# A change to a kernel

A Trainium2 kernel in raw Bass. Each change is traced through the code before it is run; then its result is given, and at the end why.

## The inputs

From the reference program:

~~~python
kernel_name = 'mk_sandwich_d1_jaxref_r4_3f0395'
_drawn_inputs = setup_inputs
def setup_inputs(seed: int=0):
    np.random.seed(seed)
    _w = jnp.asarray
    def _L0_attn_setup():
        import jax, jax.numpy as jnp
        import numpy as np
        D_MODEL = 256
        N_HEADS = 16
        D_HEAD = D_MODEL // N_HEADS
        SCALE = 1.0 / np.sqrt(D_HEAD).astype(np.float32)
        def _feature_map(x):
            return jax.nn.elu(x) + 1.0
        key = jax.random.key(seed)
        ks = jax.random.split(key, 7)
        b, s = (4, 512)
        w = 1.0 / np.sqrt(D_MODEL).astype(np.float32)
        return {'x': jax.random.normal(ks[0], (b, s, D_MODEL), dtype=jnp.float32), 'Wq': jax.random.normal(ks[1], (D_MODEL, D_MODEL), dtype=jnp.float32) * w, 'Wk': jax.random.normal(ks[2], (D_MODEL, D_MODEL), dtype=jnp.float32) * w, 'Wv': jax.random.normal(ks[3], (D_MODEL, D_MODEL), dtype=jnp.float32) * w, 'Wo': jax.random.normal(ks[4], (D_MODEL, D_MODEL), dtype=jnp.float32) * w, 'Wg': jax.random.normal(ks[5], (N_HEADS, D_MODEL), dtype=jnp.float32) * w, 'bg': jax.random.normal(ks[6], (N_HEADS,), dtype=jnp.float32) * 0.02}
    _L0_attn_in = _L0_attn_setup()
    def _L0_ffn_setup():
        import jax, jax.numpy as jnp
        import numpy as np
        EXPERTS = 8
        TOP_K = 2
        def swiglu(x, w1, w2, w3):
            h = x @ w1
            return h * jax.nn.sigmoid(h) * (x @ w2) @ w3
        key = jax.random.key(seed)
        ks = jax.random.split(key, 9)
        B, S, D = (4, 512, 256)
        H = 2 * D
        s = 0.02
        x = jax.random.normal(ks[0], (B, S, D), dtype=jnp.float32)
        gate_w = jax.random.normal(ks[1], (D, EXPERTS), dtype=jnp.float32) * s
        ew1 = jax.random.normal(ks[2], (EXPERTS, D, H), dtype=jnp.float32) * s
        ew2 = jax.random.normal(ks[3], (EXPERTS, D, H), dtype=jnp.float32) * s
        ew3 = jax.random.normal(ks[4], (EXPERTS, H, D), dtype=jnp.float32) * s
        sw1 = jax.random.normal(ks[5], (D, H), dtype=jnp.float32) * s
        sw2 = jax.random.normal(ks[6], (D, H), dtype=jnp.float32) * s
        sw3 = jax.random.normal(ks[7], (H, D), dtype=jnp.float32) * s
        return {'x': x, 'gate_w': gate_w, 'ew1': ew1, 'ew2': ew2, 'ew3': ew3, 'sw1': sw1, 'sw2': sw2, 'sw3': sw3}
    _L0_ffn_in = _L0_ffn_setup()
    _d = {'L0_attn_x': _L0_attn_in['x'], 'L0_attn_Wq': _L0_attn_in['Wq'], 'L0_attn_Wk': _L0_attn_in['Wk'], 'L0_attn_Wv': _L0_attn_in['Wv'], 'L0_attn_Wo': _L0_attn_in['Wo'], 'L0_attn_Wg': _L0_attn_in['Wg'], 'L0_attn_bg': _L0_attn_in['bg'], 'L0_ffn_gate_w': _L0_ffn_in['gate_w'], 'L0_ffn_ew1': _L0_ffn_in['ew1'], 'L0_ffn_ew2': _L0_ffn_in['ew2'], 'L0_ffn_ew3': _L0_ffn_in['ew3'], 'L0_ffn_sw1': _L0_ffn_in['sw1'], 'L0_ffn_sw2': _L0_ffn_in['sw2'], 'L0_ffn_sw3': _L0_ffn_in['sw3']}
    _x0 = _d['L0_attn_x']
    _d['L0_attn_x'] = jax.random.normal(jax.random.fold_in(jax.random.key(seed), 1), (2, 2048, 256), dtype=_x0.dtype)
    del _x0
    return _d
def setup_inputs(seed=0):
    import zlib
    import numpy as np
    out = dict(_drawn_inputs(seed))
    spreads = {}
    factors = {'L0_attn_bg': 2.829}
    for name, (base, spread) in spreads.items():
        noise = np.random.default_rng([zlib.crc32(name.encode()), seed]).standard_normal(out[name].shape)
        drawn = base * np.exp(spread * noise) if base else spread * noise
        out[name] = jnp.asarray(drawn.astype(out[name].dtype))
    for name, factor in factors.items():
        out[name] = (out[name] * factor).astype(out[name].dtype)
    return out
~~~

## The kernel

This version passes the check below. Parts that the changes do not touch are left out, as marked.

~~~python
from contextlib import ExitStack
import concourse.bass as bass
from concourse import mybir
ALU = mybir.AluOpType
ACT = mybir.ActivationFunctionType
F32 = mybir.dt.float32
F16 = mybir.dt.float16
BF16 = mybir.dt.bfloat16
U32 = mybir.dt.uint32
I32 = mybir.dt.int32
AX_X = mybir.AxisListType.X
RMAX = bass.bass_isa.ReduceOp.max
EPS = 1e-5
def sandwich_kernel(nc, x, Wq, Wk, Wv, Wo, Wg, bg, gate_w, ew1, ew2, ew3, sw1, sw2, sw3, out):
    P = 128
    B, SEQ, D = x.shape
# ... lines 17 to 22 left out
    C = SEQ // P
    TOK = B * SEQ
    E = gate_w.shape[1]
# ... lines 26 to 28 left out
    NE = E + 1
    HEAD = 2
    GROUPS = ((0, 2), (2, 4), (4, 9))
    TS = 64
    NU = P // TS
    HP = GH // 2
    MW = KC * H
    CAP = TOK + P
    ZERO = E * CAP
    ROWS = ZERO + 2 * P
    ST = TOK // P
    PAIRS, SINGLES, SLOTS = 31, 9, 32
    RT = 2 * PAIRS + SINGLES
# ... lines 42 to 48 stand in the diff
    ctx = ExitStack()
    with ctx:
# ... lines 51 to 54 left out
        xs_d = nc.dram_tensor("xs_scratch", [ROWS, DX], F32).ap()
# ... lines 56 to 58 left out
        bank = [ctx.enter_context(nc.psum_tensor(f"bank{n}", [P, 512], F32)) for n in range(8)]
        W = sb("W", [P, NE, 3, MW])
        W16 = W[:].rearrange("p e m n -> p (e m n)").bitcast(F16).rearrange(
# ... lines 62 to 65 left out
        wpart2 = sb("wpart2", [P, NE - HEAD, 3])
        w_scale = sb("w_scale", [P, 3, NE])
# ... lines 68 to 72 left out
        total = sb("total", [P, E])
        pad_row = sb("pad_row", [P, E], U32)
        zrow = sb("zrow", [P, DX])
# ... lines 76 to 88 left out
        late = W[:, HEAD:NE].rearrange("p e m n -> p (e m n)")
# ... lines 90 to 96 left out
        BATCH = 4
        NB = BATCH * B
# ... lines 99 to 116 left out
        ones = sa("ones", [P, P], BF16)
# ... lines 118 to 131 left out
        wtmp_b = [sa(f"wtmp_b{n}", [P, MW]) for n in range(2)]
# ... lines 133 to 151 left out
        before = sa("before", [P, E, NB + 1], BF16)
# ... lines 153 to 162 left out
        pA, pY, pU, X0, X1, X2 = bank[0:2], bank[2:4], bank[4], bank[5], bank[6], bank[7]
# ... lines 164 to 169 left out
        S = {n: sem(n) for n in names}
# ... lines 171 to 180 left out
        g_loaded = [[sem(f"g_loaded{n}_{w}") for w in range(2)] for n in range(2)]
        s_total = sem("s_total")
        s_counted = sem("s_counted")
        s_pad = sem("s_pad_rows")
        s_padded = sem("s_padded")
# ... lines 186 to 188 left out
        s_scale = sem("s_scale")
# ... lines 190 to 192 left out
        experts_split = sem("experts_split")
        w_scaled, w_high, w_low = sem("w_scaled"), sem("w_high"), sem("w_low")
        x_by_step = x.rearrange("b (c p) d -> c p b d", p=P)
        zero_rows = sem("zero_rows")
        def settle(eng):
            eng.nop(nofuse=True)
# ... lines 199 to 209 left out
        BIG = C // BATCH
# ... lines 211 to 218 left out
        def load_matrix(eng, e, m):
            src = (ew1[e - 1], ew2[e - 1], ew3[e - 1]) if e else (sw1, sw2, sw3)
            eng.dma_start(W[:, e, m, :].rearrange("p (c n) -> p c n", c=KC if m < 2 else HC),
                          src[m].rearrange("(c p) n -> p c n", p=P)).then_inc(s_w[e], 16)
        def load_experts(eng, first, end):
            for e in range(first, end):
                for m in range(3):
                    load_matrix(eng, e, m)
        def share_largest(eng, spread, n):
            first, end = GROUPS[n]
            eng.wait_ge(s_wmax, n + 1)
            eng.dma_start(largest_d[n][:, :], wmax[:, 0, first:end]).then_inc(s_wlargest, 16)
            eng.wait_ge(s_wlargest, 16 * (n + 1))
            eng.dma_start(spread[:, :, :].rearrange("p q e -> p (q e)"),
                          largest_d[n].rearrange("q e -> (q e)").unsqueeze(0).broadcast_to([P, P * (end - first)]))\
               .then_inc(s_wall, 16)
        def load_weight(eng, n):
            if n == 4:
                for g in range(GR):
                    eng.dma_start(wraw[:, 4, g, :], Wg[g * GH:(g + 1) * GH, :].unsqueeze(1).broadcast_to([GH, DH, D]))\
                       .then_inc(w_loaded[4], 16)
# ... lines 240 to 246 stand in the diff
                    need_dma(sp, [g_loaded[n][w] for n in range(2)], s - 2, NU)
                sp.dma_start(gates_d[s % 2].rearrange("u h n -> h u n"),
# ... lines 249 to 263 left out
            def store_xT(s):
                need(sp, S["xn2T_ready"], s + 1)
# ... lines 266 to 268 left out
                load_weight(sp, n)
            for g in range(GR):
# ... lines 271 to 276 stand in the diff
                if i + 2 < C:
                    need(sp, S["kT_ready"], i)
                if i + 2 > 0:
                    on(load_x, i + 2)
                if -1 <= i < HEAD - 1:
                    load_experts(sp, i + 1, i + 2)
                if i == HEAD + 1:
# ... lines 284 to 287 left out
                if i == 3:
                    sp.wait_ge(s_init, CONSTANTS)
                    for n in range(2):
                        sp.dma_start(xs_d[ZERO + n * P:ZERO + (n + 1) * P, :], zrow[:, :]).then_inc(zero_rows, 16)
                if i == C + 1:
# ... lines 293 to 299 stand in the diff
            def turn_weights():
                for j, n in enumerate(ORDER):
                    act.wait_ge(S["wT_done"], j + 1)
                    act.activation(free2(wT[:, n]), bank[n][:, :], ACT.Copy, scale=SCALE if n == 0 else 1.0)\
                       .then_inc(S["wT_ready"], 1)
            def normalise(dst, src, rs, sh, ready):
                for b in range(B):
                    act.activation(dst[:, b, :], src[b], ACT.Identity, bias=sh[:, b:b + 1], scale=rs[:, b:b + 1])\
                       .then_inc(S[ready], 1)
            def turn_xn(s):
                need(act, S["xT_done"], s + 1)
                need(act, S["v_done"], s - 1)
                act.activation(free2(xnT[s % 2][:, :, :]), X1[:, :], ACT.Copy).then_inc(S["xnT_ready"], 1)
            def gate(s):
                need(act, S["g_done"], s + 1)
                need(act, S["gz_ready"], 2 * s)
                for g in range(GR):
                    act.activation(eg[:, :, :].rearrange("p (u b g) t -> p g b u t", u=NU, b=B)[:, g],
                                   X2[:, g * B * P:(g + 1) * B * P].rearrange("p (b u t) -> p b u t", b=B, u=NU),
                                   ACT.Tanh, bias=hbg[:, g:g + 1], scale=0.5).then_inc(S["eg_ready"], 1)
            def norm_o(s):
                need(act, S["rstdo_ready"], 4 * (s + 1))
                need(act, S["x1_ready"], s)
                normalise(ln_o, [pY[b][:, 0:D] for b in range(B)], rso[s % 2], sho[s % 2], "ln_ready")
            def q_feature(s):
                need(act, S["q_done"], s + 1)
                need(act, S["ek_ready"], s)
                act.activation(rneg[:, :], X1[:, :], ACT.Relu, scale=-1.0).then_inc(S["rq_ready"], 1)
                need(act, S["rq_ready"], s + 1)
                need(act, S["qT_ready"], s)
                act.activation(ef[0][:, :], rneg[:, :], ACT.Exp, scale=-1.0).then_inc(S["eq_ready"], 1)
            def k_feature(s):
                need(act, S["k_done"], s + 1)
                need(act, S["eq_ready"], s + 1)
                act.activation(rneg[:, :], X2[:, :], ACT.Relu, scale=-1.0).then_inc(S["rk_ready"], 1)
                need(act, S["rk_ready"], s + 1)
                need(act, S["kT_ready"], s)
                act.activation(ef[1][:, :], rneg[:, :], ACT.Exp, scale=-1.0).then_inc(S["ek_ready"], 1)
            def scaled(m):
# ... lines 339 to 349 stand in the diff
                normalise(xn, [x_in[s % XIN][:, b, :] for b in range(B)], rs1[s % 2], sh1[s % 2], "xn_ready")
            def mask_q(s, half):
                need(act, S["qT_ready"], s + 1)
                need(act, S["A_done"], B * (s - 1))
                for c in (2 * half, 2 * half + 1):
                    act.activation(free3(qx[s % 2][:, c]), free3(qT[s % 2][:, :, :, :]), ACT.Copy,
                                   scale=qmask[:, c:c + 1]).then_inc(S["qx_ready"], 1)
# ... lines 357 to 361 left out
            def turn_y(s):
                need(act, S["PV_done"], B * (s + 1))
                need(act, S["o_done"], s - 1)
                for u in range(NU):
                    act.activation(yT[s % 2][:, :, u * TS:(u + 1) * TS],
                                   pY[u][:, 0:A * TS].rearrange("p (a t) -> p a t", t=TS), ACT.Copy)\
                       .then_inc(S["yT_ready"], 1)
            def values(s):
                need(act, S["v_done"], s + 1)
                need(act, S["PV_done"], B * (s - 1))
                for u in range(NU):
                    own = slice(u * TS, (u + 1) * TS)
                    act.activation(vpu[s % 2][own, u, :, :, DH:2 * DH].rearrange("p b h j -> p (b h) j"),
                                   X0[own, :].rearrange("p (a j) -> p a j", j=DH), ACT.Copy).then_inc(S["v_ready"], 1)
            def turn_xn2(s):
# ... lines 377 to 379 left out
                act.activation(free2(xn2T[:, :, :]), X1[:, :], ACT.Copy).then_inc(S["xn2T_ready"], 1)
            def share(s):
                act.wait_ge(s_dv, s + 1)
                act.activation(xn2[s % XB][:, :, D + 3], dv[:, s], ACT.Tanh, scale=0.5).then_inc(s_share, 1)
            for i in range(FIRST, LAST):
# ... lines 385 to 388 left out
                if 0 <= i - SPLIT - 1 < 3:
                    scaled(i - SPLIT - 1)
                    high(i - SPLIT - 1)
# ... lines 392 to 405 stand in the diff
                made[0] += 1
                ins.then_inc(s_init, 1)
# ... lines 408 to 411 left out
            link(pool.memset(ones[:, :], 1.0))
# ... lines 413 to 417 left out
            link(pool.affine_select(out=later[:, :], in_=ones[:, :], compare_op=ALU.is_gt, fill=0.0,
# ... lines 419 to 476 left out
            def gated_q(s):
# ... lines 478 to 480 left out
                for u in range(NU):
                    pool.tensor_tensor(qg[s % 2][:, u], qT[s % 2][:, :, :, u * TS:(u + 1) * TS]
                                       .rearrange("p g b t -> p b g t"),
                                       gam[s % 2].rearrange("p (u b g t) -> p u b g t", u=NU, b=B, g=GR)[:, u],
                                       ALU.mult).then_inc(S["qg_ready"], 1)
            def residual(s):
                need(pool, S["ln_ready"], B * (s + 1))
# ... lines 488 to 491 left out
            for i in range(FIRST, LAST):
                on(rstd_x, i)
                on(rstd_x1, i - 3)
                on(scatter, i - XB)
# ... lines 496 to 507 stand in the diff
                pe.wait_ge(w_loaded[n], 16 * (GR if n == 4 else 1))
                for k in range(KC):
# ... lines 510 to 513 left out
            def project(s, n, dst, done):
                need(pe, S["xnT_ready"], s + 1)
                for g in range(GR):
                    for k in range(KC):
                        last = mm(dst[:, g * B * P:(g + 1) * B * P], wT[:, n, k, g * P:(g + 1) * P],
                                  xnT[s % 2][:, k, :], start=(k == 0), stop=(k == KC - 1))
                last.then_inc(S[done], 1)
            def project_g(s):
                need(pe, S["kT_ready"], s)
                project(s, 4, X2, "g_done")
            def project_q(s):
                need(pe, S["xn2T_ready"], s - 2)
                project(s, 0, X1, "q_done")
# ... lines 527 to 529 left out
            def project_v(s):
# ... lines 531 to 537 left out
                last.then_inc(S["v_done"], 1)
# ... lines 539 to 612 left out
            def prefix(q):
# ... lines 614 to 616 left out
                mm(at, ones[:, :], before[:, :, 0:NB], start=False, stop=True).then_inc(S["prefix_done"], 1)
# ... lines 618 to 643 left out
            for i in range(FIRST, LAST):
# ... lines 645 to 661 left out
                on(turn_k, i - 1)
                on(project_o, i - 2)
# ... lines 664 to 671 stand in the diff
            dve.wait_ge(s_wall, 16 * (n + 1))
            at = slice(first, end)
            link(V.tensor_reduce(wmax[:, 1, at], spread[:, :, :].rearrange("p q e -> p e q"), AX_X, ALU.max))
            link(V.tensor_scalar(wmax[:, 0, at], wmax[:, 1, at], 1e-30, None, ALU.max))
            link(V.tensor_scalar(wmax[:, 1, at].bitcast(I32), wmax[:, 0, at].bitcast(I32), 0x7F800000, None,
                                 ALU.bitwise_and))
            link(V.tensor_scalar(w_scale[:, 0, at], wmax[:, 1, at], 4.0, None, ALU.mult))
# ... lines 679 to 685 stand in the diff
            V.memset(fresh[:, :, 1:NB + 1], 1.0).then_inc(s_vinit, 1)
            V.memset(fresh[:, :, 0:1], 0.0).then_inc(s_vinit, 1)
            V.memset(before[:, :, :], 0.0).then_inc(s_vinit, 1)
# ... lines 689 to 774 left out
            def k_feature(s):
# ... lines 776 to 778 left out
                V.scalar_tensor_tensor(free3(kT[s % 2][:, :, :, :]), X2[:, :], 1.0, ef[1][:, :], ALU.add, ALU.max)\
                 .then_inc(S["kT_ready"], 1)
# ... lines 781 to 792 left out
            def top(s):
                need(dve, S["gate_done"], s + 1)
                need(dve, S["top_ready"], 2 * B * s)
                V.tensor_copy(free2(lg[:, :, :]), X0[:, 0:B * E]).then_inc(S["lg_ready"], 1)
# ... lines 797 to 804 left out
                V.tensor_tensor(dv[:, s], mx[:, s, :, 1], mx[:, s, :, 0], ALU.subtract).then_inc(s_dv, 1)
            rt = chains["route"]
            def choose(q):
# ... lines 808 to 815 left out
                V.tensor_tensor(oh[:, :, :, :].rearrange("p n k e -> p (n k) e"),
                                iota8[:, :].unsqueeze(1).broadcast_to([P, NB * TOPK, E]),
                                choice_all[:, steps, :].rearrange("p c n -> p (c n)").unsqueeze(2)
                                .broadcast_to([P, NB * TOPK, E]), ALU.is_equal).then_inc(rt, 1)
                need(dve, S["prefix_done"], q)
                need(dve, S["chosen_ready"], q)
                V.tensor_copy(chosen[:, :, 0:1], before[:, :, NB:NB + 1]).then_inc(rt, 1)
# ... lines 823 to 828 left out
            def place_rows(q):
                steps = slice(q * BATCH, (q + 1) * BATCH)
                need(dve, S["prefix_done"], q + 1)
                V.tensor_tensor(slot[:, :, :], X0[:, 64:64 + NB * E].rearrange("p (e n) -> p e n", n=NB),
                                capoff[:, :].unsqueeze(2).broadcast_to([P, E, NB]), ALU.add).then_inc(S["slot_ready"], 1)
                need(dve, S["slot_ready"], q + 1)
                V.tensor_tensor(oh[:, :, :, :], oh[:, :, :, :],
                                slot[:, :, :].rearrange("p e n -> p n e").unsqueeze(2)
                                .broadcast_to([P, NB, TOPK, E]), ALU.mult).then_inc(rt, 1)
# ... lines 838 to 847 left out
            def largest(e):
                dve.wait_ge(s_w[e], 16 * 3)
                for m in range(3):
                    V.tensor_reduce(wpart[:, e, m:m + 1], W[:, e, m, :], AX_X, ALU.max,
                                    apply_absolute_value=True).then_inc(s_wpart, 1)
            def largest_of_parts():
# ... lines 854 to 862 stand in the diff
                    dve.wait_ge(s_scale, 1)
                m = i - SPLIT - 1
                if 1 <= m <= 3:
                    low(m - 1)
            for i in range(FIRST, LAST):
# ... lines 868 to 871 left out
                on(lambda s: weigh(s, 0), i - 2)
                on(masked_update, i - 2)
# ... lines 874 to 880 stand in the diff
                on_batch(place_rows, i - 4)
                on(totals, i - 1)
                on(k_feature, i - 1)
                if 1 <= i <= HEAD:
                    largest(i - 1)
# ... lines 886 to 895 stand in the diff
            V.tensor_copy(pad_row[:, :], tot[:, 1, :]).then_inc(s_pad, 1)
        phase_a.close()
# ... lines 898 to 902 left out
        spread_b = [sc(f"spread_b{n}", [P, P, b - a]) for n, (a, b) in enumerate(GROUPS[1:])]
        tb = sc("tb", [1, 3, 2 * SLOTS])
        tg = sc("tg", [1, 3, 2 * SLOTS, E])
# ... lines 906 to 959 left out
        units = shared[:EARLY] + routed + shared[EARLY:]
        NUNIT, T0 = len(units), EARLY + len(routed)
# ... lines 962 to 982 left out
        MIX0, ENDS = T0 + 3, NUNIT + 2
# ... lines 984 to 990 left out
        assert sorted(order) == list(range(C)) and not kept
        PLAIN = (C - 2, C - 1)
        x1_of = {k: xt[k % 2][:, :, 0:D] for k in PLAIN}
        def from_bank(c):
            return order[c] > EARLY
        def entry(eng, row, t, least, most):
            at = (t.kind == "single") * SLOTS + t.n
            return eng.value_load(tab[0:1, row, at:at + 1], min_val=least, max_val=most)
        def expert_of(eng, t):
            if not t.routed:
                return bass.ds(0, 1)
            if t.q == 0:
                eng.wait_ge(s_tab, 1)
            return bass.ds(entry(eng, 0, t, 1, E), 1)
# ... lines 1005 to 1007 left out
        def rows_of_unit(t):
            if t.routed:
# ... lines 1010 to 1016 stand in the diff
                    if t.q == 0:
                        for s in range(C - XB, C):
                            need_dma(sp, scattered, s, B * TOPK)
                        sp.wait_ge(s_padded, 16 * E)
                        sp.wait_ge(zero_rows, 32)
                        sp.wait_ge(s_tab, 1)
                    e, row = entry(sp, 0, t, 1, E), entry(sp, 1, t, 0, ZERO)
                    sp.wait_ge(experts_split, e)
                    settle(sp)
                    need(sp, T["xtT_done"], t.q - 1)
                    need(sp, T["wrow_ready"], t.q - 1)
                    sp.dma_start(xt[t.q % 2][:, 0:t.tiles, :],
                                 xs_d[bass.ds(row, t.rows), :].rearrange("(r p) w -> p r w", p=P))\
# ... lines 1030 to 1046 left out
                for c in PLAIN:
                    sp.dma_start(x1_of[c], out_by_step[order[c]]).then_inc(x1_loaded, 16)
# ... lines 1049 to 1059 stand in the diff
                    load_rows(c)
                if u == T0 + 2:
# ... lines 1062 to 1067 left out
        def tensor_b(pe):
            mm = nc.tensor.matmul
            pe.wait_ge(w_low, 3)
# ... lines 1071 to 1081 stand in the diff
                    pe.wait_ge(T["xl_ready"], routed[t.q - 2].u + 1)
                for k in range(KC):
# ... lines 1084 to 1087 left out
            def hidden(t, e, h):
                n = t.half0 + h
                R = t.rows
                x_h, x_l = (a[t.u % 2][:, 0:KC * R].rearrange("p (k r) -> p k r", k=KC) for a in (xh, xl))
                pe.wait_ge(T["xl_ready"], t.u + 1)
                for m, dst, done in ((0, pH1, "h1_done"), (1, pH2, "h2_done")):
                    bank_free(n, m)
                    for i in range(t.blocks):
                        c = h * t.blocks + i
                        for k in range(KC):
                            at = k * H + c * P
                            for s, a in ((0, x_h), (0, x_l), (1, x_h)):
                                last = mm(dst[n % 2][:, i * R:(i + 1) * R], W16[:, e, m, s, at:at + P], a[:, k, :],
                                          start=(k == 0 and s == 0 and a is x_h), stop=(k == KC - 1 and s == 1))
                    last.then_inc(T[done], 1)
# ... lines 1103 to 1127 left out
            def project(t, e):
                if t.u >= 2 and t.u - 2 <= T0:
                    pe.wait_ge(T["yo_ready"], rows_upto(t.u - 2))
                elif t.u >= 2:
                    pe.wait_ge(U["mix2"], order.index(units[t.u - 2].n) + 1)
                for h in range(t.halves):
                    pe.wait_ge(T["gl_ready"], t.half0 + h + 1)
                    for i in range(t.blocks):
                        c = h * t.blocks + i
                        for r in range(t.tiles):
                            for a, s in ((gh, 0), (gh, 1), (gl, 0)):
                                g = a[t.u % 2][h].rearrange("p (i r t) -> p i r t", i=t.blocks, r=t.tiles)
                                last = mm(pYB[t.u % 2][:, r * D:(r + 1) * D], g[:, i, r, :],
                                          W16[:, e, 2, s, c * D:(c + 1) * D],
# ... lines 1142 to 1149 stand in the diff
                    e_of[u] = expert_of(pe, t)
                if following is not None and following.routed and t.routed:
                    turn_x(following)
                late = [y for y in projected(u) if y.kind == "single" and t is not None and t.kind == "shared"]
                for y in late:
                    project(y, e_of.pop(y.u))
                if t is not None:
                    if t.kind == "single":
                        hidden_rows(t, e_of[u], 0)
                    else:
                        hidden(t, e_of[u], 0)
                    if turned is not None:
                        turn_gated(turned)
                    if t.kind == "single":
                        hidden_rows(t, e_of[u], 1)
                    else:
                        hidden(t, e_of[u], 1)
# ... lines 1167 to 1171 left out
        def scalar_b(act):
            def high_g(t, h):
                n = t.half0 + h
                if t.kind == "single":
                    act.wait_ge(T["ggT_done"], t.n + 1)
                else:
                    act.wait_ge(T["gg_ready"], n + 1)
                need(act, T["y_done"], t.u - 1)
                act.activation(gh[t.u % 2][h][:, :], (pH1 if t.kind == "single" else pH2)[n % 2][:, :], ACT.Copy)\
                   .then_inc(T["gh_ready"], 1)
            def silu(t, h, e):
                n = t.half0 + h
                act.wait_ge(T["h1_done"], n + 1)
                need(act, T["gg_ready"], n - 1)
                act.activation(sl[n % 2][:, :], pH1[n % 2][:, :], ACT.Silu, scale=w_scale[:, 0, e])\
                   .then_inc(T["silu_ready"], 1)
            def high_x(t):
                R = KC * t.rows
                if t.routed:
                    act.wait_ge(T["xtT_done"], t.q + 1)
                else:
                    need_dma(act, xsT_loaded, t.q)
                need(act, T["h2_done"], halves_upto(t.u - 2))
                act.activation(xh[t.u % 2][:, 0:R], (pT if t.routed else xsT)[t.q % 2][:, 0:R], ACT.Copy)\
                   .then_inc(T["xh_ready"], 1)
# ... lines 1197 to 1201 left out
            def weights_of_rows(t, e):
                x, done = xt[t.q % 2], tags_upto(t.q - 1)
                far, own, part = chosen2[:, 0, 0:t.tiles], chosen2[:, 1, 0:t.tiles], chosen2[:, 2, 0:t.tiles]
                act.wait_ge(T["tag_ready"], done + 2)
                need(act, T["wrow_ready"], t.q)
                act.activation(far, tag[:, t.j:t.j + t.tiles, 1], ACT.Abs).then_inc(T["tag_ready"], 1)
                act.wait_ge(T["tag_ready"], done + 3)
                act.activation(own, far, ACT.Relu, scale=-1.0, bias=1.0).then_inc(T["tag_ready"], 1)
                act.wait_ge(T["tag_ready"], done + 4)
# ... lines 1211 to 1216 left out
            def rows_out(t, e):
# ... lines 1218 to 1225 left out
                if t.routed:
                    act.wait_ge(T["wrow_ready"], t.q + 1)
                    for r in range(t.tiles):
                        act.activation(ysh[:, ETILES + (t.j + r) % RING, :], pYB[t.u % 2][:, r * D:(r + 1) * D], ACT.Copy,
                                       scale=wrow[:, t.j + r:t.j + r + 1]).then_inc(T["yo_ready"], 1)
                else:
                    act.activation(ysh[:, B * t.n:B * (t.n + 1), :].rearrange("p r d -> p (r d)"), pYB[t.u % 2][:, :],
                                   ACT.Copy, scale=w_scale[:, 2, e]).then_inc(T["yo_ready"], 1)
            def normalise_rows(c):
                act.wait_ge(U["shift_ready"], c + 1)
                need_dma(act, out_stored, c - LN)
                for b in range(B):
                    act.activation(lnc[c % LN][:, b, :], cmb[:, c % MIXED, b, :], ACT.Identity,
                                   bias=shiftc[c % 2][:, b:b + 1], scale=rsc[c % 2][:, b:b + 1])\
                       .then_inc(U["lnc_ready"], 1)
            matrices = iter([(e, m) for e in range(HEAD + AHEAD, NE) for m in range(3)])
            def load_matrices():
# ... lines 1243 to 1255 stand in the diff
                for y in projected(u - 1):
                    e = e_of.pop(y.u)
                    if y.routed or y.n <= EARLY:
                        rows_out(y, e)
                if following is not None:
                    e_of[u + 1] = expert_of(act, following)
                    if following.routed:
                        high_x(following)
                        tags(following, e_of[u + 1])
                load_matrices()
                if t is not None:
                    silu(t, 0, e_of[u])
                if prev is not None and prev.kind == "single":
                    high_g(prev, 0)
                for c in mixes.get(u - 1, ()):
                    normalise_rows(c)
                if t is not None and t.halves == 2:
                    high_g(t, 0)
                    silu(t, 1, e_of[u])
                    load_matrices()
# ... lines 1276 to 1279 left out
        def vector_b(dve):
# ... lines 1281 to 1320 left out
            def experts_of_slots():
                link(V.tensor_tensor(work, own, by_slot(te[0:1, 10:12, :]), ALU.mult))
                link(V.tensor_reduce(tb[:, 1, :], tg[:, 1], AX_X, ALU.add))
                link(V.tensor_tensor(tg[:, 2], tg[:, 0], iota8[0:1, :].unsqueeze(1).broadcast_to([1, 2 * SLOTS, E]),
                                     ALU.mult))
                link(V.tensor_reduce(tb[:, 2, :], tg[:, 2], AX_X, ALU.add))
            def rows_of_slots():
# ... lines 1328 to 1330 left out
                V.scalar_tensor_tensor(tab[:, 1, :], tb[:, 0, :], float(ZERO), tb[:, 1, :], ALU.add, ALU.add)\
                 .then_inc(s_tab, 1)
            def largest_of(e, m):
                if m == 0:
                    dve.wait_ge(s_w[e], 16 * 3)
                link(V.tensor_reduce(wpart2[:, e - HEAD, m:m + 1], W[:, e, m].unsqueeze(1), AX_X, ALU.max,
                                     apply_absolute_value=True))
            def largest_of_group(n):
                first, end = GROUPS[n]
                V.tensor_reduce(wmax[:, 0, first:end], wpart2[:, first - HEAD:end - HEAD, :], AX_X, ALU.max)\
# ... lines 1341 to 1373 stand in the diff
                t = shared[order[c]]
                if from_bank(c):
                    dve.wait_ge(T["y_done"], t.u + 1)
                    V.scalar_tensor_tensor(a, pYB[t.u % 2][:, :], w_scale[:, 2, 0:1], a, ALU.mult, ALU.add)\
# ... lines 1378 to 1408 left out
            def low_g(t, h):
                n = t.half0 + h
                dve.wait_ge(T["gh_ready"], n + 1)
                need(dve, T["y_done"], t.u - 1)
                V.tensor_tensor(gl[t.u % 2][h][:, :], (pH1 if t.kind == "single" else pH2)[n % 2][:, :],
                                gh[t.u % 2][h][:, :], ALU.subtract).then_inc(T["gl_ready"], 1)
            def gated(t, h, e):
                n = t.half0 + h
                dve.wait_ge(T["silu_ready"], n + 1)
                dve.wait_ge(T["h2_done"], n + 1)
                if t.kind == "single" and t.n >= 2:
                    dve.wait_ge(T["ggT_done"], t.n - 1)
                V.scalar_tensor_tensor((gg if t.kind == "single" else pH2)[n % 2][:, :], sl[n % 2][:, :],
                                       w_scale[:, 1, e], pH2[n % 2][:, :], ALU.mult, ALU.mult)\
                 .then_inc(T["gg_ready"], 1)
            def low_x(t):
                R = KC * t.rows
                dve.wait_ge(T["xh_ready"], t.u + 1)
# ... lines 1427 to 1435 stand in the diff
                    low_x(following)
                if prev is not None and prev.kind == "single":
                    low_g(prev, 0)
                if waiting is not None:
                    shift(waiting)
                beside(u, 0)
                if t is not None:
                    e = expert_of(dve, t)
                    gated(t, 0, e)
# ... lines 1445 to 1447 left out
                if t is not None and t.halves == 2:
                    low_g(t, 0)
                beside(u, 1)
                if steps:
                    spread_of(steps[0])
                if t is not None and t.halves == 2:
                    gated(t, 1, e)
# ... lines 1455 to 1457 left out
                if t is not None and t.halves == 2:
                    low_g(t, 1)
# ... lines 1460 to 1463 left out
                beside(u, 2)
                if u == ENDS - 1:
                    add_residual(PLAIN[0])
            shift(C - 1)
            add_residual(PLAIN[1])
# ... lines 1469 to 1477 stand in the diff
                for m in range(3):
                    pool.wait_ge(T["pool_split"], done + 3 + m)
                    settle(pool)
                    pool.tensor_copy(W16[:, e, m, 0, :], wtmp_p[:, m, :]).then_inc(T["pool_split"], 1)
                for m in range(3):
                    pool.wait_ge(T["pool_split"], done + 4 + m)
                    for k in range(2):
                        half = slice(k * MW // 2, (k + 1) * MW // 2)
                        last = m == 2 and k == 1
                        if last:
                            pool.wait_ge(T["pool_split"], done + 11)
                        pool.tensor_tensor(W16[:, e, m, 1, half], wtmp_p[:, m, half], W16[:, e, m, 0, half],
                                           ALU.subtract).then_inc(experts_split if last else T["pool_split"], 1)
            def scatter(j):
# ... lines 1492 to 1501 left out
                settle(pool)
                pool.indirect_dma_start(yt_d[:, :], bass.IndirectOffsetOnAxis(ap=dest[:, j:j + 1], axis=0),
                                        ysh[:, ETILES + j % RING, :], None).then_inc(yt_stored[j % LANES], 16)
            for n in range(2):
                pool.wait_ge(x1_stored[n], 16 * C // 2)
# ... lines 1507 to 1513 stand in the diff
                            scatter(j)
                        j += 1
            for j in range(j, RT):
                scatter(j)
        def pool_c(pool):
# ... lines 1519 to 1528 left out
            def finish(c):
                pool.wait_ge(U["lnc_ready"], B * (c + 1))
                pool.dma_start(out_by_step[order[c]], lnc[c % LN][:, :, :], accum_op=ALU.add)\
                    .then_inc(out_stored[c % LN], 16)
            pool.wait_ge(experts_split, E)
            for c in range(C):
                add_first(c)
                if c > 0:
                    rstd(c - 1)
                if c > 1:
# ... lines 1539 to 1553 stand in the diff
                pool_b(pool)
# ... lines 1555 to 1566 stand in the diff
def kernel(**inputs):
    import numpy as _np
# ... lines 1569 to 1583 left out
~~~

## The check

Each version is built for the chip and then run in the instruction-level simulator with its race detector on. The run must end, and the outputs must be finite and agree with the reference within bounds. A version can fail by a data race, a semaphore race, a deadlock, NaN or inf, wrong values, a read of memory that it has not written, or a refusal by the build. The simulator fills memory that was never written with NaN and refuses most reads of bytes that still belong to an earlier tile.

## Change 1, to the kernel above

~~~diff
--- before.py
+++ after.py
@@ -42,7 +42,7 @@
     VW = 3 * DH
     DX = D + 4
     RING, LANES = 28, 4
-    EARLY = 5
+    EARLY = 6
     assert (B, GR, KC, TOPK) == (2, 2, 2, 2) and C % 2 == 0 and HC * D == MW
     assert C * B <= 256
     assert RT >= (TOPK * TOK + E * (P - 1)) // P and E <= SINGLES <= SLOTS and PAIRS <= SLOTS
@@ -240,7 +240,7 @@
                 return
             w = (Wq, Wk, Wv, Wo)[n]
             eng.dma_start(wraw[:, n], w.rearrange("(g p) d -> p g d", p=P)).then_inc(w_loaded[n], 16)
-        def sync_a(sp):
+        def sync_a(sp, first_units):
             def store_gates(s):
                 need(sp, S["gz_ready"], 2 * (s + 1))
                 for w in range(2):
@@ -271,6 +271,8 @@
                 sp.dma_start(hbg[:, g:g + 1], bg[g * GH:(g + 1) * GH].unsqueeze(1).unsqueeze(2)
                              .broadcast_to([GH, DH, 1])).then_inc(hbg_loaded, 16)
             for i in range(FIRST, LAST):
+                if i == C + 1:
+                    first_units()
                 on(store_xT, i - 4)
                 on(store_gates, i - 1)
                 on(spread_gates, i - 1)
@@ -293,7 +295,7 @@
                     sp.wait_ge(S["PV_done"], C * B)
                     sp.wait_ge(S["state_ready"], C * NU)
                     load_experts(sp, HEAD, HEAD + AHEAD)
-        def scalar_a(act):
+        def scalar_a(act, first_units):
             load_weight(act, 4)
             load_weight(act, 3)
             act.dma_start(gw[:, :, :], gate_w.rearrange("(k p) e -> p k e", p=P)).then_inc(gw_loaded, 16)
@@ -339,11 +341,12 @@
                 act.wait_ge(s_scale, 1)
                 if m >= 2:
                     act.wait_ge(w_low, m - 1)
-                act.activation(wtmp_b[m % 2][:, :], W[:, 0, m, :], ACT.Copy, scale=w_scale[:, 1, 0:1])\
+                e = m // 3
+                act.activation(wtmp_b[m % 2][:, :], W[:, e, m % 3, :], ACT.Copy, scale=w_scale[:, 1, e:e + 1])\
                    .then_inc(w_scaled, 1)
             def high(m):
                 act.wait_ge(w_scaled, m + 1)
-                act.activation(W16[:, 0, m, 0, :], wtmp_b[m % 2][:, :], ACT.Copy).then_inc(w_high, 1)
+                act.activation(W16[:, m // 3, m % 3, 0, :], wtmp_b[m % 2][:, :], ACT.Copy).then_inc(w_high, 1)
             def norm_x(s):
                 need(act, S["rstd1_ready"], 4 * (s + 1))
                 need(act, S["xT_done"], s)
@@ -392,14 +395,29 @@
                 on(k_feature, i - 1)
                 on(norm_x, i)
                 on(share, i - 5)
+                if i == C + 1:
+                    first_units()
+                    for m in (3,):
+                        scaled(m)
+                        high(m)
+                if i == C + 2:
+                    first_units()
                 if i == 0:
                     turn_weights()
                 on(lambda s: mask_q(s, 0), i - 1)
                 on(norm_x1, i - 3)
+                if i == C + 2:
+                    first_units()
                 on(turn_y, i - 2)
                 on(values, i - 1)
                 on(turn_xn2, i - 3)
                 on(lambda s: mask_q(s, 1), i - 1)
+                if i == C + 1:
+                    for m in (4, 5):
+                        scaled(m)
+                        high(m)
+                if C + 1 <= i <= C + 2:
+                    first_units()
         def pool_a(pool):
             made = [0]
             def link(ins):
@@ -496,12 +514,7 @@
                 on(rstd_o, i - 2)
                 on(gated_q, i - 1)
                 on(residual, i - 2)
-            pool.wait_ge(s_pad, 1)
-            for e in range(E):
-                settle(pool)
-                pool.indirect_dma_start(xs_d[:, :], bass.IndirectOffsetOnAxis(ap=pad_row[:, e:e + 1], axis=0),
-                                        zrow[:, :], None).then_inc(s_padded, 16)
-        def tensor_a(pe):
+        def tensor_a(pe, first_units):
             mm = nc.tensor.matmul
             pe.wait_ge(s_init, 2)
             for n in ORDER:
@@ -664,8 +677,9 @@
                 on(turn_xn, i)
                 on(route, i - 3)
                 on(lambda s: scores(s, 0), i - 1)
-            pe.wait_ge(S["kT_ready"], C)
-            mm(X2[:, 0:E], ones[:, :], before[:, :, NB], start=True, stop=True).then_inc(s_total, 1)
+                if C + 1 <= i <= C + 2:
+                    first_units()
+            mm(X1[:, 0:E], ones[:, :], before[:, :, NB], start=True, stop=True).then_inc(s_total, 1)
         def scales(link, dve, spread, n):
             V = nc.vector
             first, end = GROUPS[n]
@@ -679,7 +693,7 @@
             link(V.reciprocal(w_scale[:, 1, at], w_scale[:, 0, at]))
             link(V.tensor_tensor(w_scale[:, 2, at], w_scale[:, 0, at], w_scale[:, 0, at], ALU.mult))
             V.tensor_tensor(w_scale[:, 2, at], w_scale[:, 2, at], w_scale[:, 0, at], ALU.mult).then_inc(s_scale, 1)
-        def vector_a(dve):
+        def vector_a(dve, first_units):
             V = nc.vector
             V.memset(state[:, :, :, :], 0.0).then_inc(s_vinit, 1)
             V.memset(chosen[:, :, 0:1], 0.0).then_inc(s_vinit, 1)
@@ -854,9 +868,10 @@
                 dve.wait_ge(s_wpart, 3 * HEAD)
                 V.tensor_reduce(wmax[:, 0, 0:HEAD], wpart[:, :, :], AX_X, ALU.max).then_inc(s_wmax, 1)
             def low(m):
+                e, k = m // 3, m % 3
                 dve.wait_ge(w_high, m + 1)
-                V.tensor_tensor(W16[:, 0, m, 1, :], wtmp_b[m % 2][:, :], W16[:, 0, m, 0, :], ALU.subtract)\
-                 .then_inc(w_low, 1)
+                V.tensor_tensor(W16[:, e, k, 1, :], wtmp_b[m % 2][:, :], W16[:, e, k, 0, :], ALU.subtract)\
+                 .then_inc(experts_split if m == 5 else w_low, 1)
             def prepare(i):
                 if i == SPLIT:
                     scales(link, dve, spread_a, 0)
@@ -874,7 +889,13 @@
                 on(gates, i - 1)
                 on(advance, i - 2)
                 on_batch(choose, i - 4)
+                if i == C + 2:
+                    low(4)
+                    low(5)
+                    first_units()
                 on(stat_x1, i - 3)
+                if i == C + 2:
+                    first_units()
                 prepare(i)
                 on(q_feature, i - 1)
                 on(lambda s: weigh(s, 1), i - 2)
@@ -886,10 +907,13 @@
                 if i == HEAD:
                     largest_of_parts()
                 on(scan, i - 1)
+                if i == C + 1:
+                    first_units()
+                    low(3)
                 on(stat_o, i - 2)
                 on(keep, i - 1)
             dve.wait_ge(s_total, 1)
-            V.tensor_copy(total[:, :], X2[:, 0:E]).then_inc(s_counted, 1)
+            V.tensor_copy(total[:, :], X1[:, 0:E]).then_inc(s_counted, 1)
             dve.wait_ge(s_counted, 1)
             link(V.tensor_tensor(tot[:, 0, :], total[:, :], capoff[:, :], ALU.add))
             link(V.tensor_scalar(tot[:, 1, :], tot[:, 0, :], rowid[:, :], None, ALU.add))
@@ -1010,7 +1034,7 @@
                 at = ETILES + t.j % RING
                 return ysh[:, at:at + t.tiles, :].rearrange("p r d -> p (r d)")
             return ysh[:, B * t.n:B * (t.n + 1), :].rearrange("p r d -> p (r d)")
-        SHARE = (0, 7)
+        SHARE = (2, 11)
         def sync_b(sp):
             def load(t):
                 if t.routed:
@@ -1049,11 +1073,20 @@
             def store_rows(c):
                 sp.wait_ge(U["sum_ready"], B * (c - PLAIN[0] + 1))
                 sp.dma_start(out_by_step[order[c]], lnc[c % LN][:, :, :]).then_inc(last_stored, 16)
+            def pad_experts():
+                sp.wait_ge(s_pad, 1)
+                for e in range(E):
+                    row = sp.value_load(pad_row[0:1, e:e + 1], min_val=0, max_val=ZERO - P)
+                    sp.dma_start(xs_d[bass.ds(row, P), :], zrow[:, :]).then_inc(s_padded, 16)
+            sp.wait_ge(S["v_done"], C)
             load(units[0])
             load(units[1])
+            yield
             for u in range(ENDS):
                 if unit_at(u + 2):
                     load(units[u + 2])
+                if u == 1:
+                    pad_experts()
                 if u in SHARE:
                     share_largest(sp, spread_b[SHARE.index(u)], 1 + SHARE.index(u))
                 for c in mixes.get(u + 1, ()):
@@ -1071,11 +1104,7 @@
             pe.wait_ge(S["probs_ready"], 2 * B * C)
             pe.wait_ge(S["um_ready"], C)
             pe.wait_ge(S["kd_ready"], 2 * C)
-            pe.wait_ge(S["ln_ready"], B * C)
-            pe.wait_ge(S["lg_ready"], C)
-            pe.wait_ge(S["slot_ready"], BIG)
-            pe.wait_ge(S["xn2T_ready"], C)
-            pe.wait_ge(s_counted, 1)
+            pe.wait_ge(S["kT_ready"], C)
             def turn_x(t):
                 need_dma(pe, xt_loaded, t.q)
                 if t.q >= 2:
@@ -1142,8 +1171,21 @@
                                           start=(c == 0 and r == 0 and a is gh and s == 0),
                                           stop=(c == HC - 1 and a is gl), skip_group_check=True)
                 last.then_inc(T["y_done"], 1)
-            e_of = {}
-            for u in range(NUNIT + 1):
+            one, two = units[0:2]
+            e_of = {u: expert_of(pe, units[u]) for u in range(2)}
+            hidden(one, e_of[0], 0)
+            hidden(one, e_of[0], 1)
+            hidden(two, e_of[1], 0)
+            yield
+            hidden(two, e_of[1], 1)
+            yield
+            pe.wait_ge(S["ln_ready"], B * C)
+            project(one, e_of.pop(0))
+            pe.wait_ge(S["lg_ready"], C)
+            pe.wait_ge(S["slot_ready"], BIG)
+            pe.wait_ge(S["xn2T_ready"], C)
+            pe.wait_ge(s_counted, 1)
+            for u in range(2, NUNIT + 1):
                 t, prev, following = unit_at(u), unit_at(u - 1), unit_at(u + 1)
                 turned = prev if prev is not None and prev.kind == "single" else None
                 if t is not None:
@@ -1243,13 +1285,35 @@
                 e, m = next(matrices, (None, None))
                 if e is not None:
                     load_matrix(act, e, m)
-            act.wait_ge(s_scale, 1)
+            one, two = units[0:2]
+            e_of = {u: expert_of(act, units[u]) for u in range(2)}
+            act.wait_ge(S["kT_ready"], C)
+            high_x(one)
+            high_x(two)
+            yield
             act.wait_ge(S["PV_done"], C * B)
             act.wait_ge(S["state_ready"], C * NU)
-            e_of = {0: expert_of(act, units[0])}
             load_matrices()
-            high_x(units[0])
-            for u in range(ENDS):
+            load_matrices()
+            yield
+            silu(one, 0, e_of[0])
+            act.wait_ge(w_low, 5)
+            act.wait_ge(experts_split, 1)
+            silu(one, 1, e_of[0])
+            high_g(one, 0)
+            yield
+            high_g(one, 1)
+            load_matrices()
+            yield
+            silu(two, 0, e_of[1])
+            high_x(units[2])
+            yield
+            high_g(two, 0)
+            silu(two, 1, e_of[1])
+            load_matrices()
+            high_g(two, 1)
+            e_of[2] = expert_of(act, units[2])
+            for u in range(2, ENDS):
                 t, prev, following = unit_at(u), unit_at(u - 1), unit_at(u + 1)
                 if following is not None and not following.routed:
                     high_x(following)
@@ -1341,33 +1405,33 @@
                  .then_inc(s_wmax, 1)
             pieces = [(e, m) for e in range(HEAD, NE) for m in range(3)]
             first_group = 3 * (GROUPS[1][1] - GROUPS[1][0])
-            TABLE, REST = 3, 8
-            SCALES2 = REST + len(pieces) - first_group + 1
-            assert first_group == 2 * TABLE
+            rest = pieces[first_group:]
+            assert first_group == 6
             def beside(u, gap):
-                turn = 3 * u + gap
-                if turn < TABLE:
+                turn, n = 3 * (u - 1) + gap - 1, 2 * (u - 4) + gap // 2
+                if turn < 3:
                     largest_of(*pieces[2 * turn])
                     largest_of(*pieces[2 * turn + 1])
-                    if turn == TABLE - 1:
+                    if turn == 2:
                         largest_of_group(1)
-                elif turn == TABLE:
+                elif turn == 3:
                     tiles_of_experts()
-                elif turn == TABLE + 1:
+                elif turn == 4:
                     rows_of_experts()
-                elif turn == TABLE + 2:
+                elif turn == 5:
                     owners_of_slots()
-                elif turn == TABLE + 3:
+                elif turn == 6:
                     experts_of_slots()
-                elif turn == TABLE + 4:
+                elif turn == 7:
                     rows_of_slots()
                     scales(link, dve, spread_b[0], 1)
-                elif turn < SCALES2 - 1:
-                    largest_of(*pieces[first_group + turn - REST])
-                    if turn == SCALES2 - 2:
+                elif u == SHARE[1] + 1 and gap == 1:
+                    scales(link, dve, spread_b[1], 2)
+                elif gap != 1 and n < len(rest):
+                    largest_of(*rest[n])
+                    if n == len(rest) - 1:
+                        assert u == SHARE[1]
                         largest_of_group(2)
-                elif turn == SCALES2:
-                    scales(link, dve, spread_b[1], 2)
             def add_rows(c):
                 a = cmb[:, c % MIXED].rearrange("p b d -> p (b d)")
                 dve.wait_ge(U["mix1"], c + 1)
@@ -1427,9 +1491,28 @@
                 need(dve, T["h2_done"], halves_upto(t.u - 2))
                 V.tensor_tensor(xl[t.u % 2][:, 0:R], (pT if t.routed else xsT)[t.q % 2][:, 0:R],
                                 xh[t.u % 2][:, 0:R], ALU.subtract).then_inc(T["xl_ready"], 1)
-            low_x(units[0])
+            one, two = units[0:2]
+            e_of = [expert_of(dve, t) for t in (one, two)]
+            dve.wait_ge(S["qg_ready"], NU * C)
+            dve.wait_ge(S["qx_ready"], 4 * C)
+            low_x(one)
+            low_x(two)
+            yield
+            gated(one, 0, e_of[0])
+            yield
+            low_g(one, 0)
+            gated(one, 1, e_of[0])
+            low_g(one, 1)
+            gated(two, 0, e_of[1])
+            yield
+            low_x(units[2])
+            low_g(two, 0)
+            beside(1, 1)
+            gated(two, 1, e_of[1])
+            low_g(two, 1)
+            beside(1, 2)
             waiting = None
-            for u in range(ENDS):
+            for u in range(2, ENDS):
                 t, prev, following = unit_at(u), unit_at(u - 1), unit_at(u + 1)
                 steps = mixes.get(u, ())
                 if following is not None:
@@ -1469,9 +1552,8 @@
         def pool_b(pool):
             BETWEEN = 2
             def split(e):
-                done = 11 * (e - 1)
-                if e > 1:
-                    pool.wait_ge(experts_split, e - 1)
+                done = 11 * (e - HEAD)
+                pool.wait_ge(experts_split, e - 1)
                 for m in range(3):
                     pool.tensor_scalar(wtmp_p[:, m, :], W[:, e, m], w_scale[:, 1, e:e + 1], 1.0,
                                        ALU.mult, ALU.mult).then_inc(T["pool_split"], 1)
@@ -1507,7 +1589,7 @@
             j = 0
             for n, (first, end) in enumerate(GROUPS):
                 pool.wait_ge(s_scale, n + 1)
-                for e in range(max(first, 1), end):
+                for e in range(max(first, HEAD), end):
                     split(e)
                     if e >= GROUPS[1][1] - 1:
                         for j in range(j, j + BETWEEN):
@@ -1539,15 +1621,20 @@
                     finish(c - 2)
             rstd(C - 1)
         phase_b.close()
+        def finish(late):
+            for _ in late:
+                pass
         with nc.Block() as block:
             @block.sync
             def _(sp):
-                sync_a(sp)
-                sync_b(sp)
+                late = sync_b(sp)
+                sync_a(sp, lambda: next(late))
+                finish(late)
             @block.scalar
             def _(act):
-                scalar_a(act)
-                scalar_b(act)
+                late = scalar_b(act)
+                scalar_a(act, lambda: next(late))
+                finish(late)
             @block.gpsimd
             def _(pool):
                 pool_a(pool)
@@ -1555,12 +1642,14 @@
                 pool_c(pool)
             @block.vector
             def _(dve):
-                vector_a(dve)
-                vector_b(dve)
+                late = vector_b(dve)
+                vector_a(dve, lambda: next(late))
+                finish(late)
             @block.tensor
             def _(pe):
-                tensor_a(pe)
-                tensor_b(pe)
+                late = tensor_b(pe)
+                tensor_a(pe, lambda: next(late))
+                finish(late)
 _INS = ['L0_attn_x', 'L0_attn_Wq', 'L0_attn_Wk', 'L0_attn_Wv', 'L0_attn_Wo', 'L0_attn_Wg', 'L0_attn_bg',
         'L0_ffn_gate_w', 'L0_ffn_ew1', 'L0_ffn_ew2', 'L0_ffn_ew3', 'L0_ffn_sw1', 'L0_ffn_sw2', 'L0_ffn_sw3']
 _OUTS = [((2, 2048, 256), 'float32')]
~~~

### Trace

1. Hunks in order.
- `EARLY` 5→6 (unit list, `T0`, `from_bank`).
- `sync_a`, `scalar_a`, `tensor_a`, `vector_a` take `first_units`. The four `*_b` functions become generators.
- `sync_a` calls it at `i == C + 1`.
- `scaled`, `high`, `low` accept m up to 5, so expert 1 joins through `wtmp_b`. m==5 increments `experts_split`.
- The ACT loop gains five resume points and m=3,4,5.
- Padding of `xs_d` moves from Pool (indirect) to SP (direct).
- The total matmul moves from `X2` to `X1`, and its `kT_ready` wait moves into `tensor_b`.
- `SHARE` becomes (2, 11) and `beside` is re-timed.
- `split` starts at e=2.
- Units 0 and 1 are written out by hand on PE, ACT and DVE.

2. Do resumes match yields?
- SP: one call, one `yield`.
- PE: calls at C+1 and C+2, two yields.
- ACT: at C+1, one before `scaled(3)` and one at the end. At C+2, one after `share`, one after `norm_x1`, one at the end. That is five calls, and `scalar_b` has five yields.
- DVE: one at C+1 after `scan`, two at C+2, and three yields.
- `share` runs at i-5, so LAST reaches C+5 and both trips exist. `finish` drains the rest, and no StopIteration arises.

3. Expert 1's split. `scaled(3)` waits `w_low` 2, `scaled(4)` waits 3, `scaled(5)` waits 4.
- `low(3)` (DVE, C+1) waits `w_high` 4, and ACT issues `high(3)` before it needs anything from `low(3)`.
- `low(4)` and `low(5)` on DVE at C+2 wait `w_high` 5 and 6, issued on ACT at the end of C+1.
- `high(m)` overwrites W through the `W16` view only after `w_scaled` m+1, so the source is already copied out.
- `w_low` ends at 5 and `experts_split` at 1. `act.wait_ge(w_low, 5)` and `act.wait_ge(experts_split, 1)` are both reachable.

4. Can `experts_split` be met by two increments? `split(2)` does `pool.wait_ge(experts_split, 1)`, which only DVE's `low(5)` can supply. Pool's own increments follow it, so the values come in order. `done = 11 * (e - HEAD)` starts at 0. One split gives 3+3+5 = 11 to `pool_split`, and the last piece waits `done + 11`. The counts agree.

5. Deadlock among the interleaved units. At the end of C+1 PE runs halves n=0, 1, 2.
- n=2 reuses the banks of n=0, so it needs `silu(one, 0)` and presumably `low_g(one, 0)`.
- ACT reaches `silu(one, 0)` at its third resume. `high_g(one, 0)` there needs `gg_ready` 1.
- DVE `gated(one, 0)` comes after `low(5)` in C+2 and needs only `silu_ready` 1 and `h2_done` 1.
- DVE `low_g(one, 0)` then sits behind `stat_x1(C-1)`. Its input is Pool's `residual(C-1)`, fed by `norm_o`, `stat_o` and `project_o(C-1)`. PE issued `project_o(C-1)` before its resume.
- The chain therefore never returns to PE's blocked point.

6. Next links.
- ACT `norm_x1(C-1)` needs `stat_x1(C-1)`, which DVE issues before its third resume.
- ACT's fourth resume, `high_g(one, 1)`, needs `gg_ready` 2, given by DVE `gated(one, 1)`. `low_g(one, 1)` then gets `gh_ready` 2.
- DVE `gated(two, 0)` needs `silu_ready` 3 from ACT's fifth resume, behind `turn_xn2(C-1)`.
- That needs PE's transposes in C+2. PE is released from n=2 once `low_g(one, 0)` has run, which DVE did earlier.
- `high_x(units[2])` on ACT needs SP's load in `sync_b`, u=0. SP's `store_xT(C-1)` needs `xn2T_ready` C, issued earlier on ACT.
- PE's `hidden(two, 1)` needs the n=1 banks, free after `low_g(one, 1)`. No cycle appears in printed lines.

7. PSUM. Is `X1` free for the total matmul? Its last reader is `turn_xn2(C-1)` on ACT, and PE's `route(C-1)` at C+2 presumably consumes `xn2T` behind `xn2T_ready`; that body is left out. DVE copies `X1` with `s_counted`, and PE waits `s_counted` before its loop at u=2.
- `project(one)` into `pYB` follows `ln_ready` B*C, which covers `norm_o`'s reads of `pY`.
- `hidden` follows `probs_ready`, `um_ready`, `kd_ready` and `kT_ready`, which fit banks `pA`, `pU` and `X2`. The bank map of `pH1`, `pH2` and `pT` is left out, and the removed `lg_ready`, `slot_ready`, `xn2T_ready` and `s_counted` waits return before u=2, the first trip that can use `pT`.

8. Padding. `pad_row[0, e]` is total plus e*CAP plus `rowid` of partition 0, presumably 0.
- The largest value for e=7 is 7*CAP+TOK = ZERO−P, equal to `max_val`. Rows row..row+127 equal the old per-partition indices.
- `zrow` is [P, DX], matching the slice. `s_padded` reaches 16*8.
- SP issues this at u=1 and first waits for it at u=4 (unit 6, the first routed one), so the order closes. `s_pad` comes at the end of `vector_a`, which does not depend on SP u=1.

9. `beside`.
- turn is 0 at (1,1), 1 at (1,2), 2 at (2,0) with `largest_of_group(1)`. SP at u=2 waits `s_wmax` 2, which is supplied.
- turns 3 to 7 run at (2,1) to (3,2), ending with `s_tab` and scales 1. SP needs `s_tab` at u=4, which is fine.
- `rest` has 21−6 = 15 pieces. n=14 falls at (11,0), so the assert `u == SHARE[1]` holds. `scales(..., 2)` is at (12,1), after SP's share at u=11.

10. Could SP block before u=11 on an expert of group 2? At u=11 it has loaded unit 13, routed q=7. Experts 1 to 3 must fill eight pairs, about 2048 of 8192 rows where about 3072 are expected. Random gating leaves room. Pool meanwhile scatters few tiles; units 6 to 11 give about 12 tiles against `RING` 28.

11. Hand-written units against the loop.
- ACT enters u=2 with `projected(1)`, unit 0, still in `e_of`, and e_of[2] set. PE enters with e_of[1] for unit 1. DVE has done `low_x(units[2])`, and its u=2 takes unit 3.
- `high_x(units[2])` rewrites `xh[0]` behind `h2_done` of unit 0. All agree.

12. SBUF reuse. `xh`, `xl`, `sl`, `gh`, `gl` and `xsT` lie where phase-a tensors were, and are now written before phase a ends on every engine. The new guards are `v_done` C (SP), `kT_ready` C, `w_low` 5 and `experts_split` 1 (ACT), and `qg_ready` and `qx_ready` (DVE). `sl` and `gh` lose their indirect cover by `slot_ready`, `s_counted` and `xn2T_ready`. The addresses are left out, so no overlap can be shown. ACT's earlier `load_matrices` keeps its `PV_done` and `state_ready` waits. The growth of the early rows in `ysh` cannot be totalled either.

13. Weighing. Every printed count, yield and wait chain closes. The riskiest new access is phase-b scratch written during C+1 and C+2. For `xl`, `dve.wait_ge(S["qx_ready"], 4 * C)` with `qg_ready` is the closing line. The forecast is a pass, with a data race in reused SBUF as the main alternative.

Verdict before the run: it passes the check (chance of passing: 72 in 100).

### Result

The version passed the check. It also gave the right result on a Trainium2 chip.

## Why change 1 passed

A near version failed with a data race:

~~~text
PsumBankConflict: PSUM bank conflict (core 0): DVE READ(bank5) and the earlier PE WRITE(bank5) both use PSUM bank 5, partitions 0-31, and nothing orders them: the earlier instruction is PE instruction #2749 and engine DVE is only synchronized with PE instructions through #2748.
Prior Instruction I-14150 :  PE Matmult out=[dt.float32@bank5_set+128:[[512, 128], [1, 8]]] in=[dt.bfloat16@before_set+8:[[72, 128], [9, 8]], dt.bfloat16@ones_set:[[128, 128], [1, 128]]] start_tensor_calc=True stop_tensor_calc=True tile_size=(128, 128) tile_position=(0, 0)  update:S[s_total]++1
[cut]
~~~

From that version to this one:

~~~diff
--- before.py
+++ after.py
@@ -680,5 +680,5 @@
                 if C + 1 <= i <= C + 2:
                     first_units()
-            mm(X0[:, 128:128 + E], ones[:, :], before[:, :, NB], start=True, stop=True).then_inc(s_total, 1)
+            mm(X1[:, 0:E], ones[:, :], before[:, :, NB], start=True, stop=True).then_inc(s_total, 1)
         def scales(link, dve, spread, n):
             V = nc.vector
@@ -914,5 +914,5 @@
                 on(keep, i - 1)
             dve.wait_ge(s_total, 1)
-            V.tensor_copy(total[:, :], X0[:, 128:128 + E]).then_inc(s_counted, 1)
+            V.tensor_copy(total[:, :], X1[:, 0:E]).then_inc(s_counted, 1)
             dve.wait_ge(s_counted, 1)
             link(V.tensor_tensor(tot[:, 0, :], total[:, :], capoff[:, :], ALU.add))
~~~

The easiest place to break was the scratch bank for the expert totals. PE issues `mm(X1[:, 0:E], ones[:, :], before[:, :, NB], ...)` straight after its phase-a loop, and DVE may still be working through earlier PE results.

The near version wrote `X0[:, 128:128 + E]`. Its message names that matmul, the one that updates `s_total`, as PE #2749 writing bank5 (`X0`). It meets a DVE read of bank5 while DVE is synchronized only through #2748. The read is not printed. It is likely `place_rows` of the last batch, which reads `X0[:, 64:64 + NB * E]` after only `prefix_done`. Disjoint columns do not help: the PSUM page's rule, which the message applies, is per bank and 32-partition quadrant.

`X1` is bank 6. No printed DVE line reads it before the copy of the totals, though some DVE bodies are left out. Its last printed reader before that copy is ACT's `turn_xn2(C-1)`, which increments `xn2T_ready`. PE's `route(C-1)` likely waits on that, though its body is left out. DVE reads the totals in `X1` only after `dve.wait_ge(s_total, 1)`. PE holds its u=2 loop behind `pe.wait_ge(s_counted, 1)`.

The trace in hindsight. Step 7 decided the bank question: it named `turn_xn2(C-1)` as the last reader of `X1` and `s_counted` as the guard after the copy. It looked at `X1` alone and did not say that `X0` could still have a DVE read pending, which is what broke the near version.

Step 7 is false in "before u=2, the first trip that can use `pT`". With `EARLY = 6`, units 0 to 5 are shared and unit 6 is the first routed one, so at u=2 the following unit 3 is still shared.

Steps 5, 7 and 12 rested on left-out lines: `bank_free`, `route`, the bank map and the SBUF addresses. Step 8 presumed `rowid` is 0, and step 10 guessed at the expert counts. The passing run settles these doubts for the checked inputs; the separate chip result shows correct output there.

To carry over. When a matmul result moves to another scratch PSUM bank, list every read or write by other engines in that whole bank that may still be pending when PE issues the write, not only those of the same columns, and find the wait PE has passed for each.
